# A change to a kernel

A Trainium2 kernel in raw Bass. Each change is traced through the code before it is run; then its result is given, and at the end why.

## The inputs

From the reference program:

~~~python
kernel_name = 'mk_sandwich_d1_jaxref_r4_d1c13b'
_drawn_inputs = setup_inputs
def setup_inputs(seed: int=0):
    np.random.seed(seed)
    _w = jnp.asarray
    def _L0_attn_setup():
        import jax, jax.numpy as jnp
        import numpy as np
        EMBED_DIM = 512
        NUM_HEADS = 16
        HEAD_DIM = EMBED_DIM // NUM_HEADS
        WINDOW = 128
        THETA = 10000.0
        def _rope_cos_sin(seq_len, dim, dtype):
            inv_freq = 1.0 / THETA ** (jnp.arange(0, dim, 2, dtype=jnp.float32) / dim)
            t = jnp.arange(seq_len, dtype=jnp.float32)
            angles = t[:, None] * inv_freq[None, :]
            angles = jnp.repeat(angles, 2, axis=-1)
            return (jnp.cos(angles).astype(dtype), jnp.sin(angles).astype(dtype))
        def _rotate_half(x):
            x2 = x.reshape(*x.shape[:-1], x.shape[-1] // 2, 2)
            rot = jnp.stack([-x2[..., 1], x2[..., 0]], axis=-1)
            return rot.reshape(x.shape)
        key = jax.random.key(seed)
        k1, k2, k3, k4 = jax.random.split(key, 4)
        x = jax.random.normal(k1, (2, 512, EMBED_DIM), dtype=jnp.float32)
        scale = 1.0 / np.sqrt(EMBED_DIM)
        W_qkv = jax.random.normal(k2, (EMBED_DIM, 3 * EMBED_DIM), dtype=jnp.float32) * scale
        W_out = jax.random.normal(k3, (EMBED_DIM, EMBED_DIM), dtype=jnp.float32) * scale
        b_out = jax.random.normal(k4, (EMBED_DIM,), dtype=jnp.float32) * 0.01
        return {'x': x, 'W_qkv': W_qkv, 'W_out': W_out, 'b_out': b_out}
    _L0_attn_in = _L0_attn_setup()
    def _L0_ffn_setup():
        import jax, jax.numpy as jnp
        import numpy as np
        D_MODEL = 512
        D_EXPERT = 2048
        EPS = 1e-08
        def ternary_quant(w):
            scale = jnp.mean(jnp.abs(w)) + EPS
            q = jnp.clip(jnp.round(w / scale), -1.0, 1.0) * scale
            return w + jax.lax.stop_gradient(q - w)
        key = jax.random.key(seed)
        k_x, k_up, k_gate, k_down = jax.random.split(key, 4)
        std_in = 1.0 / np.sqrt(D_MODEL)
        std_exp = 1.0 / np.sqrt(D_EXPERT)
        return {'x': jax.random.normal(k_x, (4, 512, D_MODEL), dtype=jnp.float32), 'W_up': jax.random.normal(k_up, (D_EXPERT, D_MODEL), dtype=jnp.float32) * std_in, 'W_gate': jax.random.normal(k_gate, (D_EXPERT, D_MODEL), dtype=jnp.float32) * std_in, 'W_down': jax.random.normal(k_down, (D_MODEL, D_EXPERT), dtype=jnp.float32) * std_exp}
    _L0_ffn_in = _L0_ffn_setup()
    _d = {'L0_attn_x': _L0_attn_in['x'], 'L0_attn_W_qkv': _L0_attn_in['W_qkv'], 'L0_attn_W_out': _L0_attn_in['W_out'], 'L0_attn_b_out': _L0_attn_in['b_out'], 'L0_ffn_W_up': _L0_ffn_in['W_up'], 'L0_ffn_W_gate': _L0_ffn_in['W_gate'], 'L0_ffn_W_down': _L0_ffn_in['W_down']}
    _x0 = _d['L0_attn_x']
    _d['L0_attn_x'] = jax.random.normal(jax.random.fold_in(jax.random.key(seed), 1), (2, 2048, 512), dtype=_x0.dtype)
    del _x0
    return _d
def setup_inputs(seed=0):
    import zlib
    import numpy as np
    out = dict(_drawn_inputs(seed))
    spreads = {}
    factors = {}
    for name, (base, spread) in spreads.items():
        noise = np.random.default_rng([zlib.crc32(name.encode()), seed]).standard_normal(out[name].shape)
        drawn = base * np.exp(spread * noise) if base else spread * noise
        out[name] = jnp.asarray(drawn.astype(out[name].dtype))
    for name, factor in factors.items():
        out[name] = (out[name] * factor).astype(out[name].dtype)
    return out
~~~

## The kernel

This version passes the check below. Parts that the changes do not touch are left out, as marked.

~~~python
from contextlib import ExitStack
import numpy as np
import concourse.bass as bass
from concourse import mybir
P = 128
F32 = mybir.dt.float32
F16 = mybir.dt.float16
F8 = mybir.dt.float8e4
I32 = mybir.dt.int32
ALU = mybir.AluOpType
ACT = mybir.ActivationFunctionType
AX = mybir.AxisListType
D = 512
H = 16
# ... lines 15 to 18 left out
TOK = BATCH * SEQ
MT = 512
NM = TOK // MT
TT = MT // P
DC = D // P
FC = F // P
NG = H // 4
# ... lines 26 to 30 left out
EPS = 1e-5
# ... lines 32 to 38 left out
PROBS, PARTS, TURNED = 4, 2, 4
HT = 2
HALVES = 2 * NM
PAIRS = FC // 2
ALL_PAIRS = HALVES * PAIRS
HELD = 4
DOWN_LAG = 2
FF_FIRST = 58
BY_PE = FF_FIRST
TAIL = ALL_UNITS + LAG + 2
END = FF_FIRST + 2 * (ALL_PAIRS + DOWN_LAG) + 8
CHUNK = 512
# ... lines 51 to 59 stand in the diff
    [("Q", 2, (2, 3))],
    [("K", 2, (0, 1))],
    [("K", 2, (2, 3))],
# ... lines 63 to 87 left out
    [("OT", 0, ()), ("OT", 1, ())],
    [("OT", 2, ()), ("V", 0, (0, 1))],
    [("V", 0, (2, 3))],
# ... lines 91 to 97 stand in the diff
    if kind == "T" or kind == "V" and idx == 0 or kind in ("Q", "K") and idx <= 1:
        return i + 1
    return i
# ... lines 101 to 109 left out
ENDS = [[] for _ in range(END)]
# ... lines 111 to 122 left out
    return max(n for n, job in enumerate(JOBS) if job in PREPARED or ENDED[job] <= FF_FIRST - 3)
# ... lines 124 to 147 left out
def at_least(engine, semaphore, value):
    if value > 0:
        engine.wait_ge(semaphore, value)
# ... lines 151 to 154 left out
def layer(nc, x, w_qkv, w_out, b_out, w_up, w_gate, w_down, cos_t, sin_t, bands, ident_in, out):
    with ExitStack() as ctx:
        def sb(name, shape, dt=F32):
            return ctx.enter_context(nc.sbuf_tensor(name, shape, dt))
        def ps(name):
            return ctx.enter_context(nc.psum_tensor(name, [P, 512], F32))
        def sem(name):
            return ctx.enter_context(nc.semaphore(name))
        def sems(name, count):
            return [sem(f"{name}{k}") for k in range(count)]
        W = sb("W", [P, 3, DC, D])
# ... lines 166 to 168 left out
        flat = [t[:].rearrange("p c n -> p (c n)") for t in ternary]
        ident = sb("ident", [P, P])
        minus_half = sb("minus_half", [P, TT])
# ... lines 172 to 176 left out
        x_in = sb("x_in", [P, TT, D])
        xnT = sb("xnT", [P, DC, MT])
        st_x, mv_x = sb("st_x", [P, TT, 6]), sb("mv_x", [P, TT, 2])
        var_x, rstd_x, minus_mean_x, shift_x = (sb(n, [P, TT]) for n in ("var_x", "rstd_x", "minus_mean_x", "shift_x"))
        rot = sb("rot", [P, 2, MT])
        swp = sb("swp", [P, MT])
        split = sb("split", [P, 2, 2, MT], F16)
# ... lines 184 to 190 left out
        parts = sb("parts", [P, PARTS, 2, 4 * P], F16)
# ... lines 192 to 196 left out
        y_sb = sb("y_sb", [P, 2, D])
        st_y, mv_y = sb("st_y", [P, TT, 6]), sb("mv_y", [P, TT, 2])
        var_y, rstd_y, minus_mean_y, shift_y = (sb(n, [P, TT]) for n in ("var_y", "rstd_y", "minus_mean_y", "shift_y"))
        X1 = sb("X1", [P, 2 * TT, D])
        xf = sb("xf", [P, D])
        xs = sb("xs", [P, 2, D], F16)
        st_f, mv_f = sb("st_f", [P, HT, 6]), sb("mv_f", [P, HT, 2])
        var_f, rstd_f, minus_mean_f, shift_f = (sb(n, [P, HT]) for n in ("var_f", "rstd_f", "minus_mean_f", "shift_f"))
        xT = sb("xT", [P, 2, HT, 2 * DC, P], F16)
        room = sb("room", [P, 8 * CHUNK])
# ... lines 207 to 220 stand in the diff
        total, w_mean, inv_mean = (sb(n, [P, 3]) for n in ("total", "w_mean", "inv_mean"))
        minus_rounder = sb("minus_rounder", [P, 1])
        mean_prod = sb("mean_prod", [P, 2])
        sig_scale, y_scale, y_scale_sq = (sb(n, [P, 1]) for n in ("sig_scale", "y_scale", "y_scale_sq"))
        spill = nc.dram_tensor("spill", [2, 2, P, MT], F16).ap()
        J_ps = [ps(f"J{b}") for b in range(3)]
        S_ps = [ps("S0"), ps("S1")]
        O_ps = ps("O")
        Y_ps = [ps("Y0"), ps("Y1")]
# ... lines 230 to 243 stand in the diff
        score_done, logit_done, exp_done, pt_done = sem("score_done"), sem("logit_done"), sem("exp_done"), sem("pt_done")
        p_hi_done, p_lo_done, av_done = sem("p_hi_done"), sem("p_lo_done"), sem("av_done")
        o_read, o_inv, o_norm = sem("o_read"), sem("o_inv"), sem("o_norm")
        job_full = sem("job_full")
        cos_done, swap_done, v_hi_done, v_lo_done = (
            sem("cos_done"), sem("swap_done"), sem("v_hi_done"), sem("v_lo_done"))
        xnT_done, oT_done, y_copied = sem("xnT_done"), sem("oT_done"), sem("y_copied")
        sin_done, rot_done, r_hi_done, r_lo_done = sem("sin_done"), sem("rot_done"), sem("r_hi_done"), sem("r_lo_done")
        x_stats, x_mv, x_var, x_rstd, x_shift, xn_done = (
            sem("x_stats"), sem("x_mv"), sem("x_var"), sem("x_rstd"), sem("x_shift"), sem("xn_done"))
        y_stats, y_mv, y_var, y_rstd, y_shift = (
            sem("y_stats"), sem("y_mv"), sem("y_var"), sem("y_rstd"), sem("y_shift"))
        yn_done, x1_done = sem("yn_done"), sem("x1_done")
        f_stats, f_mv, f_var, f_rstd, f_shift, xf_done = (
            sem("f_stats"), sem("f_mv"), sem("f_var"), sem("f_rstd"), sem("f_shift"), sem("xf_done"))
        xs_hi_done, xs_lo_done = sem("xs_hi_done"), sem("xs_lo_done")
        up_done, gate_done, sig_done, su_done, hid_done = (
            sem("up_done"), sem("gate_done"), sem("sig_done"), sem("su_done"), sem("hid_done"))
        h_hi_done, h_lo_done, down_done = sem("h_hi_done"), sem("h_lo_done"), sem("down_done")
        z_copied, z_stats, z_mv, z_var, z_pow, z_rstd, z_shift, z_done, o_done = (
            sem("z_copied"), sem("z_stats"), sem("z_mv"), sem("z_var"), sem("z_pow"), sem("z_rstd"),
            sem("z_shift"), sem("z_done"), sem("o_done"))
        abs_done, total_done, mean_done, inverses, rounded, cut_done, means = (
            sem("abs_done"), sem("total_done"), sem("mean_done"), sem("inverses"), sem("rounded"),
            sem("cut_done"), sem("means"))
        tables_scaled = sem("tables_scaled")
        x_rows = x.rearrange("b (n p) d -> p (b n) d", p=P)
        out_rows = out.rearrange("b (n p) d -> p (b n) d", p=P)
        def emptied(engine, job):
            kind, idx, tile = job
            if kind in ("Q", "K"):
                at_least(engine, swap_done, 2 * (tile * NG + idx) + (1 if kind == "Q" else 2))
# ... lines 276 to 285 left out
        def ff_emptied(engine, job):
            kind, n = job
            if kind == "U":
# ... lines 289 to 297 stand in the diff
        def weights(n, begin):
            w = (w_up, w_gate, w_down)[n]
            cols = w.shape[1]
            rows = w.rearrange("(c p) n -> p c n", p=P)
            first, at = divmod(begin, cols)
# ... lines 303 to 321 stand in the diff
            def load_x(tile, t):
                at_least(sp, job_full, NUMBER[("T", t, tile - 1)] + 1 if tile else 0)
                sp.dma_start(x_in[:, t, :], x_rows[:, tile * TT + t, :]).then_inc(x_loaded[t], 16)
            def load_x1(tile, t):
                k = tile % 2 * TT + t
                at_least(sp, stored[k], 16 * (tile // 2))
                sp.dma_start(X1[:, k, :], x_rows[:, tile * TT + t, :]).then_inc(x1_loaded[k], 16)
            def store(n):
                k = n % (2 * TT)
                sp.wait_ge(o_done, n + 1)
# ... lines 332 to 344 stand in the diff
                at_least(sp, gate_done, (half - 1) * PAIRS)
                sp.dma_start_transpose(out=xT[:, half % 2, t], in_=xs[:].rearrange("p s k -> p (s k)")
# ... lines 347 to 353 left out
            def spill_q(i, g):
                n = i * NG + g
                sp.wait_ge(r_lo_done, 2 * n + 1)
                at_least(sp, q_packed, 64 * n)
                sp.dma_start(spill[0].rearrange("s p t -> p s t"), split[:, 0]).then_inc(q_spilled, 16)
            def pack_q(i, g):
                n = i * NG + g
                sp.wait_ge(q_spilled, 16 * (n + 1))
                at_least(sp, score_done, (n - 1) * STEPS)
                for row, part in enumerate((0, 0, 1, 1)):
                    sp.dma_start(Qp[row * HD:(row + 1) * HD, g % 2],
                                 spill[0, part].rearrange("(h d) t -> d h t", h=4)).then_inc(q_packed, 16)
            def spill_k(i, g):
                n = i * NG + g
                sp.wait_ge(r_lo_done, 2 * n + 2)
                at_least(sp, k_packed, 64 * n)
                sp.dma_start(spill[1].rearrange("s p t -> p s t"), split[:, 1]).then_inc(k_spilled, 16)
            def pack_k(i, g):
                n = i * NG + g
                sp.wait_ge(k_spilled, 16 * (n + 1))
                at_least(sp, score_done, (n - 1) * STEPS)
                at_least(sp, k_carried[g % 2], 16 * (n // 2))
                for row, part in enumerate((0, 1, 0, 1)):
                    sp.dma_start(Kp[row * HD:(row + 1) * HD, g % 2],
                                 spill[1, part].rearrange("(h d) t -> d h t", h=4)).then_inc(k_packed, 16)
# ... lines 379 to 389 left out
            moves = {0: [(spill_k, 1, 0)], 1: [(pack_k, 1, 0)],
# ... lines 391 to 395 left out
                     24: [(spill_q, 0, 1)], 25: [(spill_k, 0, 1), (pack_q, 0, 1)], 26: [(pack_k, 0, 1)],
                     27: [(carry_k, 3, 0)], 29: [(carry_v, 3, 0)],
                     30: [(spill_q, 1, 1)], 31: [(pack_q, 1, 1)]}
# ... lines 399 to 421 stand in the diff
                if BY_PE <= s < ALL_UNITS:
                    turn(s)
                for move, g, ahead in moves.get(u, ()):
                    if i + ahead < NM and s >= 2:
                        move(i + ahead, g)
# ... lines 427 to 436 stand in the diff
                        if s == ff_first_slot(half) - 6 + 3 * t:
                            turn_hidden_input(half * HT + t)
                if 22 <= u < 22 + TT and i + 2 < NM:
# ... lines 440 to 450 left out
        def _(pool):
# ... lines 452 to 489 left out
            def rstd_of_z(n):
                t = n % HT
                at = slice(t, t + 1)
                pool.wait_ge(z_mv, n + 1)
                pool.tensor_scalar(var_z[:, at], mv_z[:, t, 1:2], y_scale_sq[:], EPS, ALU.mult, ALU.add).then_inc(z_var, 1)
                pool.tensor_scalar(minus_mean_z[:, at], mv_z[:, t, 0:1], -1.0, None, ALU.mult).then_inc(z_var, 1)
                pool.wait_ge(z_var, 2 * n + 1)
                pool.tensor_tensor(pow_z[:, at], var_z[:, at], minus_half[:, at], ALU.pow).then_inc(z_pow, 1)
                pool.wait_ge(z_pow, n + 1)
                pool.tensor_scalar(rstd_z[:, at], pow_z[:, at], y_scale[:], None, ALU.mult).then_inc(z_rstd, 1)
# ... lines 500 to 505 stand in the diff
                if i == 0:
                    pool.wait_ge(tables_scaled, 2)
                pool.tensor_tensor(swp[:], swp[:], sinT[:], ALU.mult).then_inc(sin_done, 1)
            def add(i, a, g):
                n = 2 * (i * NG + g) + a + 1
# ... lines 511 to 516 stand in the diff
                pool.tensor_tensor(split[:, a, 1], rot[:, a, :], split[:, a, 0], ALU.subtract).then_inc(r_lo_done, 1)
            def normalise(K):
                i, k = divmod(K, UNITS // 2)
# ... lines 520 to 522 left out
                pool.wait_ge(o_inv, K + 1)
                pool.tensor_tensor(o_n[:, g, t, :, :], o_raw[:, K % 2, :, 0:HD],
                                   rinv[:, K % 2, :].unsqueeze(2).to_broadcast([P, 4, HD]), ALU.mult).then_inc(o_norm, 1)
            def residual(n):
                k = n % (2 * TT)
                pool.wait_ge(x1_loaded[k], 16 * (n // (2 * TT) + 1))
                pool.wait_ge(yn_done, n + 1)
                pool.tensor_tensor(X1[:, k, :], X1[:, k, :], y_sb[:, n % 2, :], ALU.add).then_inc(x1_done, 1)
            def hidden_low(q):
                pool.wait_ge(h_hi_done, q + 1)
                pool.tensor_tensor(h[:, q % HELD, 1, :], hid[:, q % 2, :], h[:, q % HELD, 0, :],
                                   ALU.subtract).then_inc(h_lo_done, 1)
            def finish(n):
                k = n % (2 * TT)
                pool.wait_ge(z_done, n + 1)
# ... lines 538 to 547 stand in the diff
            for a in range(2):
                low(0, a, 0)
            for a in range(2):
                times_sin(0, a, 1)
                add(0, a, 1)
            for a in range(2):
# ... lines 554 to 561 stand in the diff
                        times_sin(tile, "QK".index(kind), g)
                        add(tile, "QK".index(kind), g)
                if s % 2 == 0 and 0 <= s - LAG - 1 < ALL_UNITS:
# ... lines 565 to 570 stand in the diff
                for kind, t, tile in ENDS[s - 4] if s >= 4 else ():
# ... lines 572 to 589 stand in the diff
            def empty(job):
                kind, g, tile = job
                number = NUMBER[job]
                bank = J_ps[BANK[number]]
                n = tile * NG + g
                if kind == "V":
# ... lines 596 to 598 left out
                    src = bank[:].rearrange("p (t h d) -> p t h d", t=TT, h=4)
# ... lines 600 to 607 left out
                elif kind == "T":
                    act.wait_ge(job_full, number + 1)
                    src = bank[:].rearrange("p (c q) -> p c q", c=DC)
# ... lines 611 to 641 left out
            def layer_norm(i, t):
                act.wait_ge(x_shift, i + 1)
                nc.scalar.activation(x_in[:, t, :], x_in[:, t, :], ACT.Identity,
                                     bias=shift_x[:, t:t + 1], scale=rstd_x[:, t:t + 1]).then_inc(xn_done, 1)
            def y_normalise(n):
                t = n % TT
                act.wait_ge(y_shift, n + 1)
                nc.scalar.activation(y_sb[:, n % 2, :], y_sb[:, n % 2, :], ACT.Identity,
                                     bias=shift_y[:, t:t + 1], scale=rstd_y[:, t:t + 1]).then_inc(yn_done, 1)
            def ff_layer_norm(n):
# ... lines 652 to 657 stand in the diff
                act.wait_ge(xf_done, n + 1)
                if n:
                    act.wait_ge(ff_turned[(n - 1) % HT], 16 * ((n - 1) // HT + 1))
                nc.scalar.activation(xs[:, 0, :], xf[:], ACT.Copy, scale=XN_SCALE).then_inc(xs_hi_done, 1)
# ... lines 662 to 666 left out
            def hidden_high(q):
                act.wait_ge(hid_done, q + 1)
                at_least(act, down_done, 2 * (q - HELD + 1))
                nc.scalar.activation(h[:, q % HELD, 0, :], hid[:, q % 2, :], ACT.Copy).then_inc(h_hi_done, 1)
            def z_copy(n):
                half, t = divmod(n, HT)
                act.wait_ge(down_done, 2 * (half * PAIRS + PAIRS - 1) + t + 1)
                at_least(act, o_done, n + 1 - HT)
                nc.scalar.activation(y2[:, t, :], Y_ps[t][:], ACT.Copy).then_inc(z_copied, 1)
# ... lines 676 to 718 stand in the diff
                if s + 1 < ALL_UNITS:
                    exp(s + 1)
                for job in ENDS[s]:
                    empty(job)
# ... lines 723 to 741 stand in the diff
                if s % 2 == 0 and 0 <= q - 1 < ALL_PAIRS:
                    hidden_high(q - 1)
                for half in range(HALVES):
                    first = ff_first_slot(half)
                    for t in range(HT):
                        if s == first - 8 + 2 * t:
                            ff_layer_norm(half * HT + t)
                        if s == first - 8 + 4 * t:
# ... lines 750 to 756 stand in the diff
        @block.vector
        def _(dve):
            def layer_norm_stats(i, t):
                dve.wait_ge(x_loaded[t], 16 * (i + 1))
                nc.vector.bn_stats(st_x[:, t, :], x_in[:, t, :]).then_inc(x_stats, 1)
            def layer_norm_moments(i):
                for t in range(TT):
                    dve.wait_ge(x_stats, i * TT + t + 1)
                    nc.vector.bn_aggr(mv_x[:, t, :], st_x[:, t, :]).then_inc(x_mv, 1)
            def empty(job):
# ... lines 767 to 784 left out
                elif kind == "V":
                    dve.wait_ge(v_hi_done, n + 1)
                    src = bank[:].rearrange("p (t h d) -> p t h d", t=TT, h=4)
# ... lines 788 to 801 left out
            def mean_of(n, number, bank):
                at = slice(n, n + 1)
# ... lines 804 to 863 left out
            def ff_low(n):
                dve.wait_ge(xs_hi_done, n + 1)
                nc.vector.scalar_tensor_tensor(xs[:, 1, :], xf[:], XN_SCALE, xs[:, 0, :],
                                               ALU.mult, ALU.subtract).then_inc(xs_lo_done, 1)
            def gated(q):
                dve.wait_ge(sig_done, q + 1)
                nc.vector.scalar_tensor_tensor(sig[:, q % 2, :], sig[:, q % 2, :], 1.0,
                                               FF_ps[FF_BANK[FF_NUMBER[("U", q)]]][:],
                                               ALU.add, ALU.mult).then_inc(su_done, 1)
            def hidden(q):
                dve.wait_ge(su_done, q + 1)
                dve.wait_ge(gate_done, q + 1)
                at_least(dve, h_lo_done, q - 1)
# ... lines 877 to 882 stand in the diff
                nc.vector.bn_stats(st_z[:, t, :], y2[:, t, :]).then_inc(z_stats, 1)
                dve.wait_ge(z_stats, n + 1)
                nc.vector.bn_aggr(mv_z[:, t, :], st_z[:, t, :]).then_inc(z_mv, 1)
# ... lines 886 to 896 stand in the diff
                                    ALU.bitwise_and).then_inc(scales, 1)
            dve.wait_ge(scales, 1)
# ... lines 899 to 901 left out
            nc.vector.tensor_tensor(p2_sq[:], p2[:], p2[:], ALU.mult).then_inc(scales, 1)
            nc.vector.tensor_scalar(o_scale[:], p2[:], 1.0 / QKV_SCALE, None, ALU.mult).then_inc(scales, 1)
            dve.wait_ge(scales, 4)
            nc.vector.tensor_scalar(w_scale[:], p2_inv[:], QKV_SCALE, None, ALU.mult).then_inc(scales, 1)
# ... lines 906 to 920 left out
            for s in range(END):
# ... lines 922 to 938 left out
                for half in range(HALVES):
                    first = ff_first_slot(half)
                    for t in range(HT):
                        if s == first - 13 + t:
# ... lines 943 to 949 stand in the diff
                    if odd:
# ... lines 951 to 956 stand in the diff
                i, u = divmod(U, UNITS)
                g, t, pair = u // STEPS, u // 2 % TT, u % 2
# ... lines 959 to 963 left out
                for a in range(2):
                    head = 2 * pair + a
                    q = Qp[:, g % 2, head, t * P:(t + 1) * P]
                    at = a * 2 * P
# ... lines 968 to 1004 left out
            def work(kind, g, tile, chunks):
                dst = J_ps[BANK[NUMBER[(kind, g, tile)]]]
# ... lines 1007 to 1013 stand in the diff
                            e = pe.matmul(dst[:, t * P:(t + 1) * P], xnT[:, c, t * P:(t + 1) * P],
                                          W[:, 2, c, g * P:(g + 1) * P], start=(c == 0), stop=(c == DC - 1))
                    return e if TT - 1 in chunks else None
                if kind in ("Q", "K"):
                    part = "QK".index(kind)
                    if 0 in chunks:
                        pe.wait_ge(w_in[part], 16)
# ... lines 1021 to 1036 left out
                if kind == "OT":
                    pe.wait_ge(o_norm, (tile * NG + g + 1) * TT)
                    src = [o_n[:, g, t].rearrange("p h d -> p (h d)") for t in range(TT)]
                else:
                    pe.wait_ge(xn_done, tile * TT + g + 1)
                    src = [x_in[:, g, c * P:(c + 1) * P] for c in range(DC)]
# ... lines 1043 to 1053 left out
            def ff_work(job):
# ... lines 1055 to 1063 left out
                half, pair = divmod(q, PAIRS)
# ... lines 1065 to 1067 left out
                if half == 0:
                    matrix = 0 if kind == "U" else 1
                    pe.wait_ge(cut_done, CHUNKS * (matrix + 1))
                w = up_q if kind == "U" else gate_q
                for a in range(2):
                    c = 2 * pair + a
                    for k in range(DC):
                        for part in range(2):
                            e = pe.matmul(dst[:, a * HT * P:(a + 1) * HT * P], w[:, k, c * P:(c + 1) * P],
                                          xT[:, half % 2, :, part * DC + k, :],
                                          start=(k == 0 and part == 0), stop=(k == DC - 1 and part == 1))
                e.then_inc(up_done if kind == "U" else gate_done, 1)
            def down(q, t):
                half, pair = divmod(q, PAIRS)
                pe.wait_ge(h_lo_done, q + 1)
                if q == 0:
                    pe.wait_ge(cut_done, 3 * CHUNKS)
                    pe.wait_ge(p_lo_done, BY_PE)
                if pair == 0:
                    at_least(pe, z_copied, (half - 1) * HT + t + 1)
                for a in range(2):
                    for part in range(2):
                        e = pe.matmul(Y_ps[t][:], h[:, q % HELD, part, (a * HT + t) * P:(a * HT + t + 1) * P],
                                      down_q[:, 2 * pair + a, :],
                                      start=(pair == 0 and a == 0 and part == 0),
                                      stop=(pair == PAIRS - 1 and a == 1 and part == 1))
                e.then_inc(down_done, 1)
# ... lines 1095 to 1100 left out
            score(1)
            for s in range(END):
                if 1 <= s <= BY_PE:
# ... lines 1104 to 1116 stand in the diff
    inv_freq = np.float32(1.0) / np.power(np.float32(10000.0), np.arange(0, HD, 2, dtype=np.float32) / np.float32(HD))
    angle = (np.arange(SEQ, dtype=np.float32)[:, None] * inv_freq[None, :]).astype(np.float64)
    sign = np.where(np.arange(HD) % 2 == 0, -1.0, 1.0)
# ... lines 1120 to 1130 left out
    for first, mask in zip((True, False), masks):
# ... lines 1132 to 1157 left out
~~~

## The check

Each version is built for the chip and then run in the instruction-level simulator with its race detector on. The run must end, and the outputs must be finite and agree with the reference within bounds. A version can fail by a data race, a semaphore race, a deadlock, NaN or inf, wrong values, a read of memory that it has not written, or a refusal by the build. The simulator fills memory that was never written with NaN and refuses most reads of bytes that still belong to an earlier tile.

## Change 1, to the kernel above

~~~diff
--- before.py
+++ after.py
@@ -51,9 +51,10 @@
 CHUNKS = D * F // P // CHUNK
 PIECE = 2 * CHUNK
 PIECES = D * F // P // PIECE
-AHEAD = 12
-SUMMED = 16
-CUT_FIRST = 6
+AHEAD = 4
+SUM_FIRST = 2
+CUT_FIRST = 9
+EARLY = 56
 ROUNDER = 1.5 * 2.0 ** 23
 FILLER = [
     [("Q", 2, (0, 1))],
@@ -91,7 +92,7 @@
 ]
 BEFORE = ([("T", t) for t in range(TT)]
           + [("Q", 0), ("K", 0), ("V", 0), ("Q", 1), ("K", 1)])
-SUM_SLOTS = {2: 0, 19: 1, 34: 2}
+SUM_SLOTS = {8: 0, 21: 1, 36: 2}
 def tile_of(kind, idx, i):
     if kind == "Y" or (kind, idx) == ("OT", 3):
         return i - 1
@@ -207,14 +208,16 @@
         sig = room[:, 0:2 * CHUNK].rearrange("p (b n) -> p b n", b=2)
         hid = room[:, 2 * CHUNK:4 * CHUNK].rearrange("p (b n) -> p b n", b=2)
         h = room[:, 4 * CHUNK:].bitcast(F16).rearrange("p (b s n) -> p b s n", b=HELD, s=2)
-        raw = room[:].rearrange("p (b n) -> p b n", b=4)
+        sum_raw = room[:].rearrange("p (b n) -> p b n", b=4)
         y2 = sb("y2", [P, HT, D])
-        ones = y2[:, 0, 0:P]
+        ones = xf[:, 0:P]
+        cut_raw = [parts[:].bitcast(F32).rearrange("p b s k -> p (b s k)"), y2[:].rearrange("p t d -> p (t d)"),
+                   xT[:, 1].bitcast(F32).rearrange("p t c q -> p (t c q)")]
         st_z, mv_z = sb("st_z", [P, HT, 6]), sb("mv_z", [P, HT, 2])
         var_z, pow_z, rstd_z, minus_mean_z, shift_z = (
             sb(n, [P, HT]) for n in ("var_z", "pow_z", "rstd_z", "minus_mean_z", "shift_z"))
         wmax, wmax_all, p2, p2_inv, p2_sq = (sb(n, [P, 1]) for n in ("wmax", "wmax_all", "p2", "p2_inv", "p2_sq"))
-        wmax_parts = sb("wmax_parts", [P, 3])
+        wmax_parts = sb("wmax_parts", [P, 4])
         p2_bits = sb("p2_bits", [P, 1], I32)
         w_scale, neg_score_scale, o_scale = (sb(n, [P, 1]) for n in ("w_scale", "neg_score_scale", "o_scale"))
         partial = sb("partial", [P, 3, CHUNKS])
@@ -230,14 +233,14 @@
         FF_ps = [J_ps[0], J_ps[1], J_ps[2], S_ps[0], S_ps[1]]
         PT_ps = Y_ps
         x_loaded, x1_loaded = sems("x_loaded", TT), sems("x1_loaded", 2 * TT)
-        w_in = [sem(f"w_{part}_in") for part in "qkv"]
+        w_in, wv_in = [sem(f"w_{part}_in") for part in "qk"], sems("wv_in", 2)
         wo_in, ident_loaded, band_in, bias_in, table_in = (
             sem("wo_in"), sem("ident_loaded"), sem("band_in"), sem("bias_in"), sem("table_in"))
         q_spilled, k_spilled, q_packed, k_packed = sem("q_spilled"), sem("k_spilled"), sem("q_packed"), sem("k_packed")
         k_carried, v_carried = sems("k_carried", 2), sems("v_carried", 2)
         p_turned = sems("p_turned", TURNED)
         ff_turned = sems("ff_turned", HT)
-        sum_loaded, cut_loaded = sems("sum_loaded", 4), sems("cut_loaded", 2)
+        sum_loaded, cut_loaded = sems("sum_loaded", 4), sems("cut_loaded", 3)
         stored = sems("stored", 2 * TT)
         set_up, wmax_parts_done, wmax_done, wmax_spread, scales = (
             sem("set_up"), sem("wmax_parts_done"), sem("wmax_done"), sem("wmax_spread"), sem("scales"))
@@ -289,9 +292,10 @@
                 at_least(engine, su_done, n + 1)
             elif kind == "G":
                 at_least(engine, hid_done, n + 1)
-        def sum_chunk_at(s):
-            c = s + SUMMED
-            return [c] if c < 3 * CHUNKS else []
+        def sum_slot(c):
+            return SUM_FIRST + (c - 2 * AHEAD) * 4 // 5
+        def sum_chunks_at(s):
+            return [c for c in range(2 * AHEAD, 3 * CHUNKS) if sum_slot(c) == s]
         def cut_chunk_at(s):
             c = s - CUT_FIRST
             return [c] if 0 <= c < 3 * CHUNKS else []
@@ -303,19 +307,15 @@
             if cols >= PIECE:
                 return rows[:, first, at:at + PIECE]
             return rows[:, first:first + PIECE // cols, :]
-        def sum_home(m):
-            return m % 4 if m < AHEAD else m % 2
-        def sum_turn(m):
-            return sum(sum_home(k) == sum_home(m) for k in range(m + 1))
         def load_for_sum(engine, m):
             n, k = divmod(m, PIECES)
-            earlier = [j for j in range(m) if sum_home(j) == sum_home(m)]
-            if earlier:
-                engine.wait_ge(abs_done, 2 * (earlier[-1] + 1))
-            where = raw[:, sum_home(m), :]
+            at_least(engine, abs_done, 2 * (m - 3))
+            where = sum_raw[:, m % 4, :]
             if n == 2:
                 where = where.rearrange("p (c n) -> p c n", n=D)
-            engine.dma_start(where, weights(n, k * PIECE)).then_inc(sum_loaded[sum_home(m)], 16)
+            engine.dma_start(where, weights(n, k * PIECE)).then_inc(sum_loaded[m % 4], 16)
+        def cut_chunk(c):
+            return cut_raw[c // 2 % 3][:, c % 2 * CHUNK:(c % 2 + 1) * CHUNK]
         block = ctx.enter_context(nc.Block())
         @block.sync
         def _(sp):
@@ -332,13 +332,11 @@
                 sp.dma_start(out_rows[:, n, :], X1[:, k, :]).then_inc(stored[k], 16)
             def load_for_cut(m):
                 n, k = divmod(m, PIECES)
-                at_least(sp, cut_done, 2 * (m - 1))
-                if m < 2:
-                    sp.wait_ge(abs_done, 2 * AHEAD)
-                where = raw[:, 2 + m % 2, :]
+                at_least(sp, cut_done, 2 * (m - 2))
+                where = cut_raw[m % 3]
                 if n == 2:
                     where = where.rearrange("p (c n) -> p c n", n=D)
-                sp.dma_start(where, weights(n, k * PIECE)).then_inc(cut_loaded[m % 2], 16)
+                sp.dma_start(where, weights(n, k * PIECE)).then_inc(cut_loaded[m % 3], 16)
             def turn_hidden_input(n):
                 half, t = divmod(n, HT)
                 sp.wait_ge(xs_lo_done, n + 1)
@@ -399,23 +397,24 @@
             for t in range(TT):
                 load_x(0, t)
             sp.dma_start(ident[:], ident_in).then_inc(ident_loaded, 16)
-            for part in range(3):
-                sp.dma_start(W[:, part], w_qkv[part].rearrange("(c p) n -> p c n", p=P)).then_inc(w_in[part], 16)
             sp.dma_start(cosT[:], cos_t[0]).then_inc(table_in, 16)
             sp.dma_start(sinT[:], sin_t[0]).then_inc(table_in, 16)
             sp.dma_start(band[:], bands[1]).then_inc(band_in, 16)
             sp.dma_start(band0[:], bands[0]).then_inc(band_in, 16)
+            spill_q(0, 0)
+            spill_k(0, 0)
+            pack_q(0, 0)
+            pack_k(0, 0)
+            for m in range(AHEAD, 3 * PIECES):
+                if sum_slot(2 * m) - 4 < 0:
+                    load_for_sum(sp, m)
             for t in range(TT):
                 load_x(1, t)
-            spill_q(0, 0)
-            pack_q(0, 0)
-            spill_k(0, 0)
-            pack_k(0, 0)
+            spill_q(0, 1)
+            spill_k(0, 1)
+            pack_q(0, 1)
+            pack_k(0, 1)
             sp.dma_start(bias_bc[:], b_out.rearrange("(a n) -> a n", a=1).to_broadcast([P, D])).then_inc(bias_in, 16)
-            spill_q(0, 1)
-            pack_q(0, 1)
-            spill_k(0, 1)
-            pack_k(0, 1)
             sp.dma_start(Wo[:], w_out.rearrange("(c p) n -> p c n", p=P)).then_inc(wo_in, 16)
             for s in range(END):
                 i, u = divmod(s, UNITS)
@@ -427,10 +426,10 @@
                 if u == 19 and i + 1 < NM:
                     load_tables(i + 1)
                 for m in range(AHEAD, 3 * PIECES):
-                    if s == max(2 * m - SUMMED - 4, 0):
+                    if s == sum_slot(2 * m) - 4:
                         load_for_sum(sp, m)
                 for m in range(3 * PIECES):
-                    if s == CUT_FIRST + 2 * m - 2:
+                    if s == CUT_FIRST + 2 * m - 3:
                         load_for_cut(m)
                 for half in range(HALVES):
                     for t in range(HT):
@@ -500,6 +499,10 @@
                 pool.wait_ge(z_rstd, n + 1)
                 pool.wait_ge(z_var, 2 * n + 2)
                 pool.tensor_tensor(shift_z[:, at], minus_mean_z[:, at], rstd_z[:, at], ALU.mult).then_inc(z_shift, 1)
+            def power_of_z(n):
+                at = slice(n % HT, n % HT + 1)
+                pool.wait_ge(z_var, 2 * n + 2)
+                pool.tensor_tensor(pow_z[:, at], var_z[:, at], minus_half[:, at], ALU.pow).then_inc(z_pow, 1)
             def times_sin(i, a, g):
                 n = 2 * (i * NG + g) + a + 1
                 pool.wait_ge(swap_done, n)
@@ -511,6 +514,20 @@
                 pool.wait_ge(cos_done, n)
                 pool.wait_ge(sin_done, n)
                 pool.tensor_tensor(rot[:, a, :], rot[:, a, :], swp[:], ALU.add).then_inc(rot_done, 1)
+            def high(i, a, g):
+                n = i * NG + g
+                pool.wait_ge(rot_done, 2 * n + a + 1)
+                at_least(pool, (q_spilled, k_spilled)[a], 16 * n)
+                pool.tensor_scalar(split[:, a, 0], rot[:, a, :], 1.0, None, ALU.mult).then_inc(r_hi_done, 1)
+            def layer_norm(i, t):
+                pool.wait_ge(x_shift, i + 1)
+                pool.tensor_scalar(x_in[:, t, :], x_in[:, t, :], rstd_x[:, t:t + 1], shift_x[:, t:t + 1],
+                                   ALU.mult, ALU.add).then_inc(xn_done, 1)
+            def y_normalise(n):
+                t = n % TT
+                pool.wait_ge(y_shift, n + 1)
+                pool.tensor_scalar(y_sb[:, n % 2, :], y_sb[:, n % 2, :], rstd_y[:, t:t + 1], shift_y[:, t:t + 1],
+                                   ALU.mult, ALU.add).then_inc(yn_done, 1)
             def low(i, a, g):
                 n = 2 * (i * NG + g) + a + 1
                 pool.wait_ge(r_hi_done, n)
@@ -538,10 +555,9 @@
                 pool.tensor_tensor(X1[:, k, :], X1[:, k, :], y2[:, n % HT, :], ALU.add).then_inc(o_done, 1)
             def to_whole(c):
                 n, m = c // CHUNKS, c // 2
-                chunk = raw[:, 2 + m % 2, c % 2 * CHUNK:(c % 2 + 1) * CHUNK]
-                pool.wait_ge(cut_loaded[m % 2], 16 * (m // 2 + 1))
+                pool.wait_ge(cut_loaded[m % 3], 16 * (m // 3 + 1))
                 pool.wait_ge(inverses, n + 1)
-                pool.tensor_scalar(chunk, chunk, inv_mean[:, n:n + 1], ROUNDER, ALU.mult, ALU.add).then_inc(rounded, 1)
+                pool.tensor_scalar(cut_chunk(c), cut_chunk(c), inv_mean[:, n:n + 1], ROUNDER, ALU.mult, ALU.add).then_inc(rounded, 1)
             rstd_of_x(0)
             pool.wait_ge(wmax_done, 1)
             pool.partition_all_reduce(wmax_all[:], wmax[:], P, bass.bass_isa.ReduceOp.max).then_inc(wmax_spread, 1)
@@ -554,8 +570,12 @@
                 low(0, a, 1)
             for s in range(END):
                 i, u = divmod(s, UNITS)
+                for c in cut_chunk_at(s):
+                    to_whole(c)
                 for kind, g, tile in ENDS[s - 2] if s >= 2 else ():
                     if kind in ("Q", "K"):
+                        if s - 2 < EARLY:
+                            high(tile, "QK".index(kind), g)
                         low(tile, "QK".index(kind), g)
                 for kind, g, tile in ENDS[s]:
                     if kind in ("Q", "K"):
@@ -565,6 +585,11 @@
                     normalise((s - LAG - 1) // 2)
                 if u == 9 and i + 1 < NM:
                     rstd_of_x(i + 1)
+                if 11 <= u < 11 + TT and s < EARLY:
+                    layer_norm(i + 1, u - 11)
+                for kind, t, tile in ENDS[s - 3] if 3 <= s else ():
+                    if kind == "Y" and s - 3 < EARLY:
+                        y_normalise(tile * TT + t)
                 for kind, t, tile in ENDS[s - 1] if s >= 1 else ():
                     if kind == "Y":
                         rstd_of_y(tile, t)
@@ -572,18 +597,19 @@
                     if kind == "Y":
                         residual(tile * TT + t)
                 q = (s - FF_FIRST) // 2 - 1
-                if s % 2 == 0 and 0 <= q < ALL_PAIRS:
+                if s % 2 == 0 and 0 <= q < ALL_PAIRS - 1:
                     hidden_low(q)
-                for c in cut_chunk_at(s):
-                    to_whole(c)
                 for half in range(HALVES):
                     first = ff_first_slot(half)
                     if s == first - 10:
                         rstd_of_half(half)
                     for t in range(HT):
                         if s == first + 2 * (PAIRS + DOWN_LAG) - 2 + t + 2:
-                            rstd_of_z(half * HT + t)
-                        if s == first + 2 * (PAIRS + DOWN_LAG) - 2 + t + 4:
+                            if half == HALVES - 1:
+                                power_of_z(half * HT + t)
+                            else:
+                                rstd_of_z(half * HT + t)
+                        if s == first + 2 * (PAIRS + DOWN_LAG) - 2 + t + 4 and half < HALVES - 1:
                             finish(half * HT + t)
         @block.scalar
         def _(act):
@@ -652,6 +678,8 @@
                 t = n % HT
                 act.wait_ge(f_shift, n // HT + 1)
                 at_least(act, xs_lo_done, n)
+                if n == 0:
+                    act.wait_ge(total_done, 3)
                 nc.scalar.activation(xf[:], X1[:, n % (2 * TT), :], ACT.Identity,
                                      bias=shift_f[:, t:t + 1], scale=rstd_f[:, t:t + 1]).then_inc(xf_done, 1)
             def ff_high(n):
@@ -676,43 +704,48 @@
             def z_normalise(n):
                 t = n % HT
                 act.wait_ge(z_shift, n + 1)
-                nc.scalar.activation(y2[:, t, :], y2[:, t, :], ACT.Identity,
+                src = y2[:, t, :]
+                if n >= (HALVES - 1) * HT:
+                    src = Y_ps[t][:]
+                    act.wait_ge(o_done, n + 1 - HT)
+                nc.scalar.activation(y2[:, t, :], src, ACT.Identity,
                                      bias=shift_z[:, t:t + 1], scale=rstd_z[:, t:t + 1]).then_inc(z_done, 1)
             def absolute_sum(c):
                 m = c // 2
-                act.wait_ge(sum_loaded[sum_home(m)], 16 * sum_turn(m))
-                chunk = raw[:, sum_home(m), c % 2 * CHUNK:(c % 2 + 1) * CHUNK]
+                act.wait_ge(sum_loaded[m % 4], 16 * (m // 4 + 1))
+                chunk = sum_raw[:, m % 4, c % 2 * CHUNK:(c % 2 + 1) * CHUNK]
                 nc.scalar.activation(chunk, chunk, ACT.Abs,
                                      accum_out=partial[:, c // CHUNKS, c % CHUNKS:c % CHUNKS + 1]).then_inc(abs_done, 1)
-            def absolute_sums(m):
-                absolute_sum(2 * m)
-                absolute_sum(2 * m + 1)
-                if m >= 1 and m + 3 < AHEAD:
-                    load_for_sum(act, m + 3)
             def sign(c):
-                n, m = c // CHUNKS, c // 2
+                n = c // CHUNKS
                 at = slice(c % CHUNKS * CHUNK, (c % CHUNKS + 1) * CHUNK)
                 act.wait_ge(rounded, c + 1)
-                nc.scalar.activation(flat[n][:, at], raw[:, 2 + m % 2, c % 2 * CHUNK:(c % 2 + 1) * CHUNK], ACT.Sign,
+                nc.scalar.activation(flat[n][:, at], cut_chunk(c), ACT.Sign,
                                      bias=minus_rounder[:], saturate=False).then_inc(cut_done, 1)
+            for part in range(2):
+                act.dma_start(W[:, part], w_qkv[part].rearrange("(c p) n -> p c n", p=P)).then_inc(w_in[part], 16)
+            for c in range(0, DC, 2):
+                act.dma_start(W[:, 2, c:c + 2], w_qkv[2, c * P:(c + 2) * P].rearrange("(c p) n -> p c n", p=P)
+                              ).then_inc(wv_in[c // 2], 16)
             for t in range(TT):
                 layer_norm(0, t)
-            for m in range(4):
-                load_for_sum(act, m)
             act.wait_ge(set_up, 7)
             for job in PREPARED[:TT]:
                 empty(job)
-            for m in range(3):
-                absolute_sums(m)
+            act.wait_ge(wv_in[1], 16)
+            for m in range(AHEAD):
+                load_for_sum(act, m)
+            for c in range(4):
+                absolute_sum(c)
             act.wait_ge(scales, 7)
             rotated_high(("Q", 0, 0))
-            absolute_sums(3)
+            absolute_sum(4)
             empty(("V", 0, 0))
+            absolute_sum(5)
             rotated_high(("K", 0, 0))
-            for m in range(4, 7):
-                absolute_sums(m)
+            for c in range(6, 2 * AHEAD):
+                absolute_sum(c)
             rotated_high(("Q", 1, 0))
-            absolute_sums(7)
             exp(0)
             for s in range(END):
                 i, u = divmod(s, UNITS)
@@ -723,19 +756,17 @@
                 for U in high_units(s):
                     p_high(U)
                 for job in ENDS[s - 2] if s >= 2 else ():
-                    if job[0] in ("Q", "K"):
+                    if job[0] in ("Q", "K") and s - 2 >= EARLY:
                         rotated_high(job)
                 if s == 0:
                     rotated_high(("K", 1, 0))
-                if 11 <= u < 11 + TT and i + 1 < NM:
+                if 11 <= u < 11 + TT and i + 1 < NM and s >= EARLY:
                     layer_norm(i + 1, u - 11)
                 for kind, t, tile in ENDS[s - 3] if s >= 3 else ():
-                    if kind == "Y":
+                    if kind == "Y" and s - 3 >= EARLY:
                         y_normalise(tile * TT + t)
-                for c in sum_chunk_at(s):
+                for c in sum_chunks_at(s):
                     absolute_sum(c)
-                    if c % 2 and c // 2 + 3 < AHEAD:
-                        load_for_sum(act, c // 2 + 3)
                 for c in cut_chunk_at(s - 1):
                     sign(c)
                 q = (s - FF_FIRST) // 2
@@ -750,7 +781,7 @@
                             ff_high(half * HT + t)
                         if s == first + 2 * (PAIRS + DOWN_LAG) - 2 + t + 3:
                             z_normalise(half * HT + t)
-                        if s == first + 2 * (PAIRS + DOWN_LAG) - 2 + t:
+                        if s == first + 2 * (PAIRS + DOWN_LAG) - 2 + t and half < HALVES - 1:
                             z_copy(half * HT + t)
                 if s % 2 == 0 and 0 <= q < ALL_PAIRS:
                     gate_curve(q)
@@ -877,6 +908,32 @@
                 nc.vector.scalar_tensor_tensor(hid[:, q % 2, :], FF_ps[FF_BANK[FF_NUMBER[("G", q)]]][:],
                                                0.5 * H_SCALE / XN_SCALE ** 2, sig[:, q % 2, :],
                                                ALU.mult, ALU.mult).then_inc(hid_done, 1)
+            def hidden_low(q):
+                dve.wait_ge(h_hi_done, q + 1)
+                nc.vector.tensor_tensor(h[:, q % HELD, 1, :], hid[:, q % 2, :], h[:, q % HELD, 0, :],
+                                        ALU.subtract).then_inc(h_lo_done, 1)
+            def last_statistics(n):
+                t = n % HT
+                at = slice(t, t + 1)
+                half = n // HT
+                dve.wait_ge(down_done, 2 * (half * PAIRS + PAIRS - 1) + t + 1)
+                nc.vector.bn_stats(st_z[:, t, :], Y_ps[t][:]).then_inc(z_stats, 1)
+                dve.wait_ge(z_stats, n + 1)
+                nc.vector.bn_aggr(mv_z[:, t, :], st_z[:, t, :]).then_inc(z_mv, 1)
+                dve.wait_ge(z_mv, n + 1)
+                nc.vector.tensor_scalar(var_z[:, at], mv_z[:, t, 1:2], y_scale_sq[:], EPS, ALU.mult, ALU.add).then_inc(z_var, 1)
+                nc.vector.tensor_scalar(minus_mean_z[:, at], mv_z[:, t, 0:1], -1.0, None, ALU.mult).then_inc(z_var, 1)
+            def last_shift(n):
+                at = slice(n % HT, n % HT + 1)
+                dve.wait_ge(z_pow, n + 1)
+                nc.vector.tensor_scalar(rstd_z[:, at], pow_z[:, at], y_scale[:], None, ALU.mult).then_inc(z_rstd, 1)
+                dve.wait_ge(z_rstd, n + 1)
+                dve.wait_ge(z_var, 2 * n + 2)
+                nc.vector.tensor_tensor(shift_z[:, at], minus_mean_z[:, at], rstd_z[:, at], ALU.mult).then_inc(z_shift, 1)
+            def finish(n):
+                k = n % (2 * TT)
+                dve.wait_ge(z_done, n + 1)
+                nc.vector.tensor_tensor(X1[:, k, :], X1[:, k, :], y2[:, n % HT, :], ALU.add).then_inc(o_done, 1)
             def z_statistics(n):
                 t = n % HT
                 dve.wait_ge(z_copied, n + 1)
@@ -886,11 +943,16 @@
             for t in range(TT):
                 layer_norm_stats(0, t)
             layer_norm_moments(0)
-            for part in range(3):
+            for part in range(2):
                 dve.wait_ge(w_in[part], 16)
                 nc.vector.tensor_reduce(wmax_parts[:, part:part + 1], W[:, part].rearrange("p c n -> p (c n)"), AX.X,
                                         ALU.max, apply_absolute_value=True).then_inc(wmax_parts_done, 1)
-            dve.wait_ge(wmax_parts_done, 3)
+            for part in range(2):
+                dve.wait_ge(wv_in[part], 16)
+                nc.vector.tensor_reduce(wmax_parts[:, 2 + part:3 + part],
+                                        W[:, 2, 2 * part:2 * part + 2].rearrange("p c n -> p (c n)"), AX.X,
+                                        ALU.max, apply_absolute_value=True).then_inc(wmax_parts_done, 1)
+            dve.wait_ge(wmax_parts_done, 4)
             nc.vector.tensor_reduce(wmax[:], wmax_parts[:], AX.X, ALU.max).then_inc(wmax_done, 1)
             dve.wait_ge(wmax_spread, 1)
             nc.vector.tensor_scalar(p2_bits[:], wmax_all[:].bitcast(I32), 0x7F800000, None,
@@ -943,7 +1005,7 @@
                             ff_statistics(half * HT + t)
                         if s == first - 8 + 4 * t:
                             ff_low(half * HT + t)
-                        if s == first + 2 * (PAIRS + DOWN_LAG) - 2 + t + 1:
+                        if s == first + 2 * (PAIRS + DOWN_LAG) - 2 + t + 1 and half < HALVES - 1:
                             z_statistics(half * HT + t)
                 q, odd = divmod(s - FF_FIRST, 2)
                 if 0 <= q < ALL_PAIRS:
@@ -951,6 +1013,13 @@
                         hidden(q)
                     else:
                         gated(q)
+            hidden_low(ALL_PAIRS - 1)
+            for t in range(HT):
+                last_statistics((HALVES - 1) * HT + t)
+            for t in range(HT):
+                last_shift((HALVES - 1) * HT + t)
+            for t in range(HT):
+                finish((HALVES - 1) * HT + t)
         @block.tensor
         def _(pe):
             def score(U):
@@ -1007,7 +1076,8 @@
                 e = None
                 if kind == "V":
                     if 0 in chunks:
-                        pe.wait_ge(w_in[2], 16)
+                        pe.wait_ge(wv_in[0], 16)
+                        pe.wait_ge(wv_in[1], 16)
                         pe.wait_ge(xnT_done, TT * (tile + 1))
                     for t in chunks:
                         for c in range(DC):
@@ -1104,13 +1174,13 @@
                     transpose_probs(s - 1)
                 if s + 2 < ALL_UNITS:
                     score(s + 2)
-                q, t = divmod(s - FF_FIRST, 2)
-                if 0 <= q - DOWN_LAG < ALL_PAIRS:
-                    down(q - DOWN_LAG, t)
                 for kind, g, tile, chunks in pieces_at(s):
                     fill(kind, g, tile, chunks)
                 if 0 <= s - LAG < ALL_UNITS:
                     weighted_values(s - LAG)
+                q, t = divmod(s - FF_FIRST, 2)
+                if 0 <= q - DOWN_LAG < ALL_PAIRS:
+                    down(q - DOWN_LAG, t)
                 for job in ff_jobs_at(s):
                     ff_work(job)
 def rope_tables():
~~~

### Trace

1. Hunks in order.
- Constants: `AHEAD` 12 to 4, `SUM_FIRST = 2`, `CUT_FIRST` 6 to 9, `EARLY = 56`; `SUM_SLOTS` 8, 21, 36.
- `ones` moves from `y2` to `xf`. Cutting leaves `room` for `cut_raw` = `parts`, `y2`, `xT[:, 1]`. `wmax_parts` gets four columns.
- Semaphores: `w_in` has two, `wv_in` is new, `cut_loaded` has three.
- Sum and cut schedules and loads are rewritten; the SP prologue is reordered.
- Pool gains `high`, `layer_norm`, `y_normalise` (early slots) and `power_of_z`; `to_whole` moves to the top of its slot; the last `hidden_low`, `rstd_of_z`, `finish` leave Pool.
- ACT: a `total_done` wait, last `z_normalise` from `Y_ps`, W loads on its queue, sums reordered.
- DVE: the W maximum in four parts, a tail after the loop. PE: two V waits, `down` later in the slot.

2. Cut buffers. F = 2048, so CHUNKS = 16, PIECE = 1024 fp32, and 24 pieces. `parts` holds 2·2·512 fp16 = 4096 B, `y2` 2·512 fp32 = 4096 B, `xT[:, 1]` 2·8·128 fp16 = 4096 B: each one piece. Load m waits `cut_done` for 2(m-2), meaning both chunks of m-3 have been read by `sign`. `cut_loaded[m % 3]` reaches 16(m//3+1). m=0 loads at s=6, m=23 at s=52; the last `sign` is at s=57.

3. Does a later owner overwrite these early? The last piece in `parts` is m=21, signed at s=52 and 53; the DMA-turned path that the printed lines show starts with unit 58 (`BY_PE <= s`). The body of `p_high` is left out. `y2` is next written by ACT's `z_copy`, whose wait on `down_done` follows PE's wait for `cut_done` 48 in `down(0, t)`. `xT[:, 1]` is next filled by half 1, where `gate_done` for (1-1)·8 = 0 adds no wait. But `xs_lo_done` >= 3 follows ACT's `ff_high(2)` at or after s=66, behind `sign(47)` on ACT's strict FIFO queue, so the transposing DMA is ordered.

4. Sum buffers. `at_least(engine, abs_done, 2 * (m - 3))` covers the chunks of m-4 in slot m%4. ACT loads m=0..3, and the prologue sums chunks 0..7. `sum_slot(8)` = 2 and `sum_slot(10)` = 3, so SP issues m=4 and 5 before its loop, needing `abs_done` 2 and 4, which ACT reaches before its first `rotated_high`. m=6 goes at s=1 with `abs_done` 6. No cycle there. The last chunk, 47, is at s=33, before the FF uses `room`.

5. Are the means in time? Chunk 15 is summed at s=7 against slot 8, 31 at 20 against 21, 47 at 33 against 36. Pool meets `to_whole(0)` at s=9. The placement of the DVE reduction is in lines left out; no cycle is visible.

6. `ones` in `xf`: the first `xf` write is ACT at s=50. Whether `total_done` follows the ones matmul is not printed. However `sign(32)` on ACT at s=42 needs `rounded` 33, which needs `inverses` 3, the result of the last mean. That is earlier on ACT than the `xf` write.

7. Shared `r_hi_done`: ACT gives 1..4, and Pool's prologue `low(0, 1, 1)` waits 4 before Pool gives 5. At the switch at slot 56, Pool's `high` for an end E is at E+2, ahead of the `add` of an end at E+2. With Q and K ends two or more slots apart, ACT's wait on `rot_done` follows Pool's increment. The middle of `FILLER` is left out, so exact ends are not read.

8. `xn_done`: Pool handles tiles 1 and 2 (slots 11..14 and 43..46), ACT tile 3 at s=75, after a later `x_shift` from Pool. Operands are SBUF tensors and [P,1] scalars, legal on Pool. `y_normalise` has the same handover; Y slots are not printed.

9. SP prologue: `spill_k(0, 1)` waits `r_lo_done` 4, coming from ACT's s=0 `rotated_high` and Pool's prologue. These need the group-0 spills and packs, which stand earlier. W: `wv_in[0]` and `wv_in[1]` each reach 16, and PE waits both.

10. `h_lo_done` now has two writers. NM = 8, HALVES = 16, PAIRS = 8, so ALL_PAIRS = 128. Pool runs `if s % 2 == 0 and 0 <= q < ALL_PAIRS - 1: hidden_low(q)`, so q=0..126; q=126 is at s = 58+2·127 = 312. DVE then runs `hidden_low(ALL_PAIRS - 1)`, q=127, after its loop. Is Pool's increment for 126 ordered before DVE's for 127?

11. DVE's wait is `dve.wait_ge(h_hi_done, q + 1)` = 128. Those come from ACT's `hidden_high`, which waits `hid_done` 128 and `down_done` 2·(127-4+1) = 248. Pool's `hidden_low(126)` needs `h_hi_done` 127 but gates neither. DVE's `hidden(127)` waits `at_least(dve, h_lo_done, q - 1)` = 126, that is, lows 0..125 only. `down_done` 248 covers pairs 0..123 only, which need `h_lo_done` at most 124. So nothing makes low 126 finish before low 127 increments.

12. Can PE confuse them? `down(126, t)` waits `pe.wait_ge(h_lo_done, 127)`. The 126 proven increments plus DVE's one make 127 while Pool is still writing `h[:, 126 % 4 = 2, 1, :]`. PE would then read the low half of pair 126 unwritten or stale from pair 122. `down(126)` is at s=58+2·128=314, the slot where ACT issues `hidden_high(127)`; PE's queue gives no order against Pool. The overview page of the Trainium skill says engines run in parallel and synchronize only through semaphores. Could attention traffic order it? Units end at 256, so no. Could the earlier half's z work? Half 14's Pool steps are at slots 302..305, ahead of low 126, so they release nothing after it.

13. The passing version had one writer, Pool, where the count named the pair. That single-writer property is gone.

14. Tail otherwise: DVE's z counters follow Pool's for n=29, since `hidden(127)` waits low 125 (s=310), after Pool's z work and `finish(29)` (s=305). `power_of_z(30)` waits `z_var` 62, given by DVE, and `last_shift` waits `z_pow`. ACT's read of `Y_ps[t]` follows DVE's `bn_stats` through `z_shift`. This closes.

15. Weighing: most of the change is carefully ordered. The uncovered place is `h_lo_done` at pair 126, where a Pool increment and a DVE increment can each bring PE's wait to 127. It exists in the dependency graph whatever the timing; a data race on `h` slot 2 is its consequence. The forecast is that the semaphore race is reported first.

Verdict before the run: it fails with a semaphore race (chance of passing: 14 in 100).

### Result

The version failed with a semaphore race.

~~~text
SemaphoreRace: DVE (I-11343) increments semaphore 204:h_lo_done from 127 to 128 and is not ordered after PE (I-22572)'s wait for it >= 127, which can be met by Pool (I-3879) (incremented it to 127) and also by this update: on hardware the wait may pass after either.
~~~

## Trying a fix

Steps 10 to 12 found it: Pool's `hidden_low(126)` takes `h_lo_done` to 127 and DVE's `hidden_low(127)` takes it to 128, while PE's wait for 127 is in `down(126, t)`. DVE can itself wait for 127 before its subtraction, which restores the count's order.

~~~diff
--- before.py
+++ after.py
@@ -911,4 +911,5 @@
             def hidden_low(q):
                 dve.wait_ge(h_hi_done, q + 1)
+                dve.wait_ge(h_lo_done, q)
                 nc.vector.tensor_tensor(h[:, q % HELD, 1, :], hid[:, q % 2, :], h[:, q % HELD, 0, :],
                                         ALU.subtract).then_inc(h_lo_done, 1)
~~~

DVE's increment to 128 now follows all 127 Pool increments, so it cannot stand in for one that PE counts. No cycle is seen: Pool's low 126 at slot 312 needs only `h_hi_done` 127 and comes before Pool's `power_of_z`, which needs DVE's tail. Counters `z_var`, `z_rstd`, `z_shift` and `o_done` change writer behind the same order. The remaining risk is a handover at `EARLY`, where left-out slots decide `r_hi_done` and `yn_done`. Chance of passing: 83 in 100.

The patched version passed the check.

The run confirms that the added wait ends the reported race without a deadlock; the patched version was not run on a chip. This cures the fault: DVE's last increment now follows Pool's. It gives up only the overlap of the last two low halves. The same wait could stand just before `hidden_low(ALL_PAIRS - 1)`. The forecast's `EARLY` risk rests on left-out slots; no run tested that handover alone.

## Why change 1 failed

The deciding rule, a settled point about waits for at least a count: an increment that the wait did not count is safe when it is ordered after the wait, or after the increments that the wait counted. DVE's last increment had neither order. Before the change Pool's queue gave the second, since one engine made every increment.

A chip is exposed too (not run): engines synchronize only through semaphores, says the Trainium skill's overview, so PE could read `h[:, 2, 1, :]` with pair 122's values while Pool writes pair 126.

The trace in hindsight. The forecast was right, by the true cause. Steps 10 to 12 decided it, and their slots and counts hold when recounted. Step 7 rested on an assumed spacing of Q and K ends, and steps 3, 5 and 8 partly on lines left out; the result does not show these separately, but the patched version keeps those hunks untouched and passed, so the checker found no fault in them. The data race in step 15 was named as a consequence, and the check reports none in the patched version.

To carry over. When some trips of a loop move to another engine but still increment the same counting semaphore, take each wait on it and each increment that the wait does not count: the increment must be ordered after the wait or after the increments that the wait counts. If it is ordered after neither, passing the wait no longer shows which item is ready.
